# A change to a kernel

A Trainium2 kernel in raw Bass. Each change is traced through the code before it is run; then its result is given, and at the end why.

## The kernel

This version passes the check below. Parts that the changes do not touch are left out, as marked.

~~~python
from contextlib import ExitStack
import numpy as np
import concourse.bass as bass
from concourse import mybir
F32 = mybir.dt.float32
BF16 = mybir.dt.bfloat16
U32 = mybir.dt.uint32
I32 = mybir.dt.int32
U8 = mybir.dt.uint8
ALU = mybir.AluOpType
ACT = mybir.ActivationFunctionType
AX = mybir.AxisListType
P = 128
BATCH, SEQ, D = 32, 64, 256
TOK = BATCH * SEQ
NT = TOK // P
# ... lines 17 to 19 left out
NE, TOPK = 8, 2
F0 = 1024
M1 = 512
GT = TOPK * NT + NE - 1
PH, PKEYS, PDK = 8, 64, 128
PE_N = PKEYS * PKEYS
# ... lines 26 to 30 left out
NC, G2, SUB = PE_N // P, 2 * P, 16
# ... lines 32 to 42 left out
        self.sem, self.n = sem, 0
    def up(self):
        self.n += 1
        return self.sem, 1
class Space:
    pass
def bcast(a, names, shape, /, **sizes):
    return a.rearrange(names, **sizes).to_broadcast(shape)
def memory(nc, root):
    m = Space()
    def sb(name, shape, dt=F32):
# ... lines 54 to 61 stand in the diff
    m.iota8 = sb("iota8", [P, NT, NE])
    m.iotag = sb("iotag", [P, GT, NE])
    m.b1c = sb("b1c", [P, NE, F0 // P])
    m.m1c = sb("m1c", [P, NE, M1 // P])
    m.m2c = sb("m2c", [P, NE, M1 // P])
    m.ybias = sb("ybias", [P, NE, D])
    m.cond1 = sb("cond1", [COND + 2, BATCH])
    m.gg1 = sb("gg1", [COND + 2, NE])
    m.rw = sb("rw", [P, KD, NE])
    m.wgw = sb("wgw", [P, KD, NE])
# ... lines 72 to 74 left out
    m.gate = sb("gate", [P, NT, TOPK])
    m.slots = sb("slots", [P, TOPK, NT], U32)
# ... lines 77 to 84 left out
    m.tokens4 = sb("tokens4", [P, 4 * D])
    m.weights = sb("weights", [P, NE * REG])
    m.hmask = sb("hmask", [P, 8, 1])
    mask4 = sb("mask4", [P, SEQ // 4], U32)
    m.mask4, m.mask8 = mask4, mask4[:, :].bitcast(U8)
    m.mneg = sb("mneg", [P, 1, SEQ])
    m.valid = sb("valid", [P, 3])
    m.mx = sb("mx", [P, 2, HEADS])
    m.nmx = sb("nmx", [P, 2, HEADS])
    m.rsum = sb("rsum", [P, 2, HEADS])
    m.rinv = sb("rinv", [P, 2, HEADS])
    m.ssq = sb("ssq", [P, NT])
    m.rms = sb("rms", [P, NT])
# ... lines 98 to 104 stand in the diff
    m.idx8 = sb("idx8", [P, NT, 8], U32)
    m.ntile = sb("ntile", [P, NE])
    m.upto_e = sb("upto_e", [P, NE])
    m.base_e = sb("base_e", [P, NE])
    m.thr = sb("thr", [P, NE, 16])
    m.sums = sb("sums", [P, NT, NE])
    m.slot_r = sb("slot_r", [P, TOPK, NT])
    m.slot_t = sb("slot_t", [P, TOPK, NT])
    m.slot_f = sb("slot_f", [P, TOPK, NT])
    m.te = sb("te", [P, GT, NE])
# ... lines 115 to 121 stand in the diff
        def carve(*shape):
            nonlocal at
            n = int(np.prod(shape))
            piece, at = m.weights[:, at:at + n], at + n
            if len(shape) == 1:
                return piece
            names = " ".join(f"d{j}" for j in range(len(shape)))
            return piece.rearrange(f"p ({names}) -> p {names}", **{f"d{j}": shape[j] for j in range(len(shape))})
        return carve
    carve = carver((NE - NA) * REG)
# ... lines 132 to 138 left out
    m.prb = [carve(HEADS, SEQ), by_head(m.tokens4[:, :])]
# ... lines 140 to 145 left out
    m.gmod = m.tokens4[:, 0:2 * D].rearrange("p (n d) -> p n d", n=2)
    m.xnt = m.tokens4[:, 2 * D:].rearrange("p (n c t) -> p n c t", n=2, c=KD)
# ... lines 148 to 151 left out
    m.rows_hot = [m.hs[k][:, :].bitcast(BF16).rearrange("p (i j) -> p i j", j=P) for k in range(TOPK)]
    m.tiles_hot = [m.ht[k][:, 0:3 * NT * GT // 2].bitcast(BF16).rearrange("p (m i j) -> p m i j", m=3, j=GT) for k in range(TOPK)]
# ... lines 154 to 157 left out
    m.hid = carve(NC, G2)
    m.hidf = m.hid.rearrange("p c t -> p (c t)")
# ... lines 160 to 163 left out
    m.up = carve(NC, D)
    m.wkey = carve(KD, 2 * PH * PKEYS)
    m.xnT = carve(KD, TOK)
    m.placed = carve(P * SUB // 2).bitcast(BF16).rearrange("p (t a) -> p t a", t=SUB)
    m.iota_hi = m.iotag[:, :, :].rearrange("p j e -> p (j e)")[:, 0:NC * SUB // 2].bitcast(BF16).rearrange("p (a t) -> p a t", t=SUB)
    m.iota_lo = m.iotap[:, 0:P // 2].bitcast(BF16)
    attf = m.att[:, :, :].rearrange("p n d -> p (n d)")
    m.lo, m.hi, m.hw = [], [], []
    for n in range(2):
        o = n * 2048
# ... lines 174 to 180 stand in the diff
    m.w16 = s0[:, 512:640]
    m.j16 = s0[:, 640:768].bitcast(U32)
    m.packs = s1[:, 0:384]
    m.di = s1[:, 384:512].bitcast(BF16).rearrange("p (s m h) -> p s m h", s=2, m=16)
    m.key_f = s1[:, 512:768]
    m.i1h = s1[:, 768:832].bitcast(BF16)
    m.i2h = s1[:, 832:896].bitcast(BF16)
    m.q_h = s1[:, 896:960].bitcast(BF16)
    m.cand = m.ybias_f[:, 0:432].rearrange("p (h j) -> p h j", h=PH)
    m.cand2 = m.ybias_f[:, 432:864].rearrange("p (h j) -> p h j", h=PH)
# ... lines 191 to 195 left out
    m.prod2 = m.rest.bitcast(BF16).rearrange("p (m n) -> p m n", m=16)
# ... lines 197 to 199 left out
    m.wpart = [m.xg[1 + n][:, 0:P * 3 // 2].bitcast(BF16).rearrange("p (a n) -> p a n", a=3) for n in range(2)]
# ... lines 201 to 205 left out
consts hmask_ready vbd_zero iotax_ready
ld_wq ld_wkvo ld_xt0 ld_xt1 ld_mask ld_x ld_small ld_w0 ld_w1 ld_rows ld_bias ld_keys ld_down ld_up
qk_proj qk_copied kbd_made v_proj v_copied scored masked nmx_ready exps_done rsum_read probs_ready
turned_p pts_copied weighed ots_copied out_proj att_kept squared
ssq_scaled sqrt_done ones_set cond_wide mod_done att_modulated att_turned xnt_copied logits_done
score_ready summed counted placed rows_ready inverse_summed slots_ready tiles_ready inverse_ready gate_diff gate_exp gate_ready
ld_first0 ld_first1 ld_first2 ld_second0 ld_second1 ld_second2 ld_second3
ld_xg0 ld_xg1 ld_xg2 st_ys0 st_ys1
x_turned xgt_copied h_done bcol_ready h_gelu y_done ys_ready
ld_mix0 ld_mix1 ld_mix2 ld_mix3 ld_mix4 ld_mix5 ld_mix6 ld_mix7 mixed
# ... lines 216 to 222 stand in the diff
    return {n: root.enter_context(nc.semaphore(n)) for n in SEMAPHORES}
def constants_pool(e, m, s, own):
    e.memset(m.ident[:, :], 0.0).then_inc(*own.up())
    e.wait_ge(own.sem, own.n)
    e.affine_select(out=m.ident[:, :], in_=m.ident[:, :], compare_op=ALU.not_equal,
                    fill=1.0, base=0, pattern=[[-1, P]], channel_multiplier=1)
    e.memset(m.ones[:, :], 1.0).then_inc(*own.up())
    e.wait_ge(own.sem, own.n)
    e.affine_select(out=m.lower[:, :], in_=m.ones[:, :], compare_op=ALU.is_gt,
                    fill=0.0, base=0, pattern=[[1, P]], channel_multiplier=-1)
# ... lines 233 to 255 left out
def loads_sp(e, m, s, io):
# ... lines 257 to 265 left out
    e.dma_start(m.x_sb[:, :, :], io["x"].rearrange("(n p) d -> p n d", p=P)).then_inc(s["ld_x"], 16)
    small = 0
    for dst, src in ((m.rw[:, :, :], rows(io["routerT"])), (m.wgw[:, :, :], rows(io["wg_W"])),
# ... lines 269 to 272 left out
                     (m.ybias[:, :, :], bcast(io["b2"], "(a e) d -> a e d", [P, NE, D], a=1)),
# ... lines 274 to 287 left out
def attention_pe(e, m, s):
    banks, ident = m.banks, m.ident
# ... lines 290 to 297 left out
    def queries_keys(g, part):
        w, c = (m.wq, m.wk)[part // KD], part % KD
        b = projection_bank("qk_copied", 4 * g + part + 1)
        if part == 0:
# ... lines 302 to 304 left out
        if g == 0 and part == KD:
# ... lines 306 to 355 left out
    for part in range(4):
        queries_keys(0, part)
# ... lines 358 to 360 left out
    for part in range(3):
        queries_keys(1, part)
# ... lines 363 to 376 left out
def attention_dve(e, m, s, own):
    banks = m.banks
    e.wait_ge(s["ld_mask"], 32)
    e.tensor_scalar(m.mneg[:, 0, :], m.mask8, -BIG, None, ALU.mult)
    e.tensor_scalar(m.scm[0][:, 0, :], m.mask8, -1.0, 1.0, ALU.mult, ALU.add).then_inc(*own.up())
# ... lines 382 to 386 left out
    e.tensor_tensor(m.valid[:, 2:3], m.valid[:, 0:1], m.valid[:, 1:2], ALU.mult).then_inc(*own.up())
    e.wait_ge(own.sem, own.n)
    e.wait_ge(s["hmask_ready"], 1)
    def keys(i):
# ... lines 391 to 394 left out
        for bb in range(2):
            t0 = tl + bb * SEQ
            for c in range(KD):
                q = e.tensor_tensor(m.kbd[bb][:, c, :, :], m.kt[g % 2][:, c:c + 1, t0:t0 + SEQ].to_broadcast([P, 8, SEQ]),
                                    m.hmask[:, :, :].to_broadcast([P, 8, SEQ]), ALU.mult)
        q.then_inc(s["kbd_made"], 1)
    def values(i):
        for bb in range(2):
# ... lines 403 to 409 left out
            for par in range(2):
                half = slice(par * SEQ, (par + 1) * SEQ)
                q = e.tensor_copy(m.vbd[i % 3][bb][half, :, par * DH:(par + 1) * DH],
                                  banks[half, vb, 0:P].rearrange("p (h d) -> p h d", h=8))
# ... lines 414 to 427 left out
    def exponents(i):
# ... lines 429 to 432 left out
        e.tensor_tensor(m.scm[n], banks[:, B_S:B_S + 2, :].rearrange("p a (h t) -> p (a h) t", h=8),
                        m.mneg[:, :, :].to_broadcast([P, HEADS, SEQ]), ALU.add).then_inc(s["masked"], 1)
# ... lines 435 to 437 left out
        e.tensor_scalar(m.nmx[:, n, :], m.mx[:, n, :], -(DH ** -0.5), None, ALU.mult).then_inc(s["nmx_ready"], 1)
# ... lines 439 to 443 left out
    def normalise(i):
# ... lines 445 to 448 left out
        e.tensor_scalar(m.rinv[:, n, :], m.rinv[:, n, :], m.valid[:, 2:3], None, ALU.mult).then_inc(*own.up())
        e.wait_ge(own.sem, own.n)
        e.tensor_tensor(m.prb[n], m.prb[n], bcast(m.rinv[:, n, :], "p (h o) -> p h o", [P, HEADS, SEQ], o=1),
                        ALU.mult).then_inc(s["probs_ready"], 1)
# ... lines 453 to 473 left out
def attention_act(e, m, s, own):
    banks = m.banks
    turn = 0
    def take_projection(g, part):
        dst, c = (m.qt, m.kt)[part // KD], part % KD
        e.wait_ge(s["qk_proj"], 4 * g + part + 1)
        if g >= 2 and part == 0:
            e.wait_ge(s["scored"], 4 * (g - 2) + 4)
        e.copy(dst[g % 2][:, c, :], banks[:, PROJ[turn % 2], :]).then_inc(s["qk_copied"], 1)
# ... lines 483 to 492 left out
    def take_turned(i):
# ... lines 494 to 496 left out
        e.copy(m.pts[:, 0:4, :].rearrange("p h t -> p (h t)"), banks[:, B_T, :])
        e.copy(m.pts[:, 4:8, :].rearrange("p h t -> p (h t)"), banks[:, B_T + 1, :]).then_inc(s["pts_copied"], 1)
# ... lines 499 to 503 left out
    for part in range(4):
        turn += 1
        take_projection(0, part)
    turn += 4
    exponentials(0)
    for part in range(3):
        turn += 1
        take_projection(1, part)
# ... lines 512 to 523 left out
def scale_sums_dve(e, s, dst, src, eps, own):
    e.tensor_scalar(dst, src, 1.0 / D, eps, ALU.mult, ALU.add).then_inc(s["ssq_scaled"], 1)
# ... lines 526 to 533 left out
    banks = m.banks
# ... lines 535 to 564 left out
def modulation_dve(e, m, s, own):
    banks = m.banks
# ... lines 567 to 573 left out
    for i in range(NT):
        n = i % 2
        e.wait_ge(s["mod_done"], i + 1)
        e.scalar_tensor_tensor(m.gmod[:, n, :], banks[:, n, D:2 * D], 1.0, m.rsbc[:, :], ALU.add, ALU.mult).then_inc(*own.up())
        e.wait_ge(own.sem, own.n)
        e.scalar_tensor_tensor(m.att[:, i, :], m.att[:, i, :], m.rms[:, i:i + 1], m.gmod[:, n, :],
                               ALU.mult, ALU.mult).then_inc(*own.up())
        e.wait_ge(own.sem, own.n)
        e.tensor_tensor(m.att[:, i, :], m.att[:, i, :], banks[:, n, 0:D], ALU.add).then_inc(s["att_modulated"], 1)
    e.wait_ge(s["logits_done"], NT)
    e.tensor_copy(m.logit[:, :, :].rearrange("p a b -> p (a b)"), banks[:, 4, 0:NT * NE]).then_inc(s["score_ready"], 1)
def modulation_act(e, m, s, own):
    def widen(i):
# ... lines 587 to 589 left out
        e.copy(m.condx[0:COND + 1, n, :].rearrange("p (b s) -> p b s", b=2),
               bcast(m.silu1[:, 2 * i:2 * i + 2], "p (b s) -> p b s", [COND + 1, 2, SEQ], s=1)).then_inc(s["cond_wide"], 1)
# ... lines 592 to 598 left out
    for i in range(NT):
# ... lines 600 to 605 left out
        e.copy(m.xnt[:, n, :, :].rearrange("p c t -> p (c t)"), m.banks[:, 2 + n, 0:2 * P]).then_inc(s["xnt_copied"], 1)
# ... lines 607 to 610 left out
def route_dve(e, m, s, r, own):
    banks, score = m.banks, m.logit
# ... lines 613 to 622 left out
    for k in range(TOPK):
        q = e.tensor_tensor(m.onehot[:, k, :, :], m.iota8[:, :, :], m.idx8[:, :, k:k + 1].to_broadcast([P, NT, NE]), ALU.is_equal)
    q.then_inc(*own.up())
    e.wait_ge(own.sem, own.n)
    e.tensor_tensor(m.both[:, :, :], m.onehot[:, 0, :, :], m.onehot[:, 1, :, :], ALU.add).then_inc(*own.up())
    e.wait_ge(own.sem, own.n)
    src = m.both[:, :, :]
    for w, dst in zip((1, 2, 4, 8), (m.before[:, :, :], m.sums[:, :, :]) * 2):
        e.tensor_copy(dst[:, 0:w, :], src[:, 0:w, :])
        e.tensor_tensor(dst[:, w:, :], src[:, w:, :], src[:, 0:NT - w, :], ALU.add).then_inc(*own.up())
# ... lines 633 to 636 left out
    e.tensor_tensor(m.thr[:, :, :], bcast(banks[:, 5, 0:NE], "p (a o) -> p a o", [P, NE, 16], o=1), m.iota16[:, :, :],
                    ALU.is_gt).then_inc(*own.up())
    e.wait_ge(own.sem, own.n)
    e.tensor_reduce(m.ntile[:, :], m.thr[:, :, :], AX.X, ALU.add).then_inc(*own.up())
    e.wait_ge(own.sem, own.n)
    src = m.ntile[:, :]
    for w, dst in zip((1, 2, 4), (m.upto_e[:, :], m.base_e[:, :], m.upto_e[:, :])):
        e.tensor_copy(dst[:, 0:w], src[:, 0:w])
        e.tensor_tensor(dst[:, w:], src[:, w:], src[:, 0:NE - w], ALU.add).then_inc(*own.up())
# ... lines 646 to 649 left out
    e.tensor_tensor(m.te[:, :, :], m.iotag[:, :, :], bcast(m.upto_e[:, :], "p (o a) -> p o a", [P, GT, NE], o=1),
# ... lines 651 to 654 left out
    e.scalar_tensor_tensor(m.sums[:, :, :], bcast(m.base_e[:, :], "p (o a) -> p o a", [P, NT, NE], o=1), float(P),
                           banks[:, 4, 0:NT * NE].rearrange("p (n k) -> p n k", k=NE), ALU.mult, ALU.add).then_inc(*own.up())
    placed = own.n
    e.wait_ge(own.sem, tiles_past)
    e.tensor_reduce(m.te_f[:, :], m.te[:, :, :], AX.X, ALU.add).then_inc(*own.up())
    tiles_counted = own.n
    e.wait_ge(own.sem, placed)
    for k in range(TOPK):
        q = e.tensor_tensor(m.onehot[:, k, :, :], m.onehot[:, k, :, :], m.sums[:, :, :], ALU.mult)
# ... lines 664 to 668 left out
    e.tensor_reduce(m.slot_f[:, :, :], m.onehot[:, :, :, :], AX.X, ALU.add).then_inc(*own.up())
    e.wait_ge(own.sem, own.n)
    e.tensor_copy(m.slots[:, :, :], m.slot_f[:, :, :]).then_inc(s["slots_ready"], 1)
    e.tensor_scalar(m.slot_t[:, :, :], m.slot_f[:, :, :], 1.0 / P, 0.5 / P - 0.5, ALU.mult, ALU.add).then_inc(*own.up())
    e.wait_ge(own.sem, own.n)
    e.tensor_scalar(m.slot_t[:, :, :], m.slot_t[:, :, :], ROUND, None, ALU.add).then_inc(*own.up())
    e.wait_ge(own.sem, own.n)
    e.tensor_scalar(m.slot_t[:, :, :], m.slot_t[:, :, :], -ROUND, None, ALU.add).then_inc(*own.up())
    e.wait_ge(own.sem, own.n)
    e.scalar_tensor_tensor(m.slot_r[:, :, :], m.slot_t[:, :, :], -float(P), m.slot_f[:, :, :], ALU.mult, ALU.add).then_inc(*own.up())
    e.wait_ge(own.sem, own.n)
    by_tile = lambda a: bcast(a, "p (i o) -> p i o", [P, NT, GT], o=1)
    for k in range(TOPK):
        rows, tiles = m.rows_hot[k], m.tiles_hot[k]
        e.tensor_tensor(tiles[:, 0, :, :], bcast(m.iotag[:, :, 0], "p (o j) -> p o j", [P, NT, GT], o=1),
                        by_tile(m.slot_t[:, k, :]), ALU.is_equal).then_inc(*own.up())
        e.tensor_tensor(rows, bcast(m.iotap[:, :], "p (o j) -> p o j", [P, NT, P], o=1),
                        bcast(m.slot_r[:, k, :], "p (i o) -> p i o", [P, NT, P], o=1), ALU.is_equal)
        e.wait_ge(own.sem, own.n)
        e.tensor_scalar(tiles[:, 1, :, :], tiles[:, 0, :, :], m.token_p[:, 0:1], None, ALU.mult)
        e.tensor_tensor(tiles[:, 2, :, :], tiles[:, 0, :, :], by_tile(m.token_t[:, :]), ALU.mult).then_inc(s["rows_ready"], 1)
    e.wait_ge(s["inverse_summed"], r + 1)
    e.tensor_copy(m.inverse[:, :], banks[:, 6, 0:GT]).then_inc(s["inverse_ready"], 1)
def route_pe(e, m, s, r):
    banks = m.banks
    e.wait_ge(s["summed"], r + 1)
    e.matmul(banks[:, 5, 0:NE], m.ones[:, :], m.sums[:, NT - 1, :], start=True, stop=True).then_inc(s["counted"], 1)
    e.matmul(banks[:, 4, 0:NT * NE], m.lower[:, :], m.both[:, :, :].rearrange("p a b -> p (a b)"), start=True, stop=False)
    e.matmul(banks[:, 4, 0:NT * NE], m.ones[:, :], m.before[:, :, :].rearrange("p a b -> p (a b)"), start=False, stop=True
             ).then_inc(s["placed"], 1)
    for k in range(TOPK):
        e.wait_ge(s["rows_ready"], TOPK * r + k + 1)
        for i in range(NT):
            for part in (1, 2):
                q = e.matmul(banks[:, 6, 0:GT], m.rows_hot[k][:, i, :], m.tiles_hot[k][:, part, i, :],
                             start=(k == 0 and i == 0 and part == 1), stop=(k == 1 and i == NT - 1 and part == 2))
# ... lines 705 to 721 left out
def experts0_pe(e, m, s):
    banks = m.banks
# ... lines 724 to 730 left out
    def outputs(j):
        x = expert_of(e, m, j)
        by = B_Y + j % 2
        e.wait_ge(s["h_gelu"], j + 1)
        if j > 1:
            e.wait_ge(s["ys_ready"], j - 1)
        for c in range(F0 // P):
            q = e.matmul(banks[:, by, 0:D], m.ht[j % 2][:, c * P:(c + 1) * P], m.weights[:, bass.ds(x * REG + 2048 + c * D, D)],
                         start=(c == 0), stop=(c == F0 // P - 1))
        q.then_inc(s["y_done"], 1)
# ... lines 741 to 743 left out
    for j in range(GT):
# ... lines 745 to 749 left out
        for half in range(2):
            for c in range(4 * half, 4 * half + 4):
                for k in range(KD):
                    q = e.matmul(banks[:, B_H + 2 * (j % 2) + half, (c % 4) * P:(c % 4 + 1) * P], w[:, k, c * P:(c + 1) * P],
# ... lines 754 to 759 left out
        else:
            outputs(j - 1)
    outputs(GT - 1)
def experts0_dve(e, m, s, own):
    banks = m.banks
# ... lines 765 to 769 left out
    def outputs(j):
        x = expert_of(e, m, j)
        e.wait_ge(s["y_done"], j + 1)
        if j > 1:
            e.wait_ge(s[f"st_ys{j % 2}"], 16 * (j // 2))
        e.tensor_tensor(m.ys[j % 2][:, :], banks[:, B_Y + j % 2, 0:D], m.ybias_f[:, bass.ds(x * D, D)], ALU.add).then_inc(s["ys_ready"], 1)
    e.wait_ge(s["tiles_ready"], 1)
    inputs(0)
    for j in range(GT):
# ... lines 779 to 784 left out
        if j > 0:
            outputs(j - 1)
    outputs(GT - 1)
def experts0_act(e, m, s):
    banks = m.banks
    for j in range(GT):
# ... lines 791 to 794 left out
        for c in range(8):
            if c % 4 == 0:
                e.wait_ge(s["h_done"], 2 * j + c // 4 + 1)
            q = e.activation(m.ht[n][:, c * P:(c + 1) * P], banks[:, B_H + 2 * n + c // 4, (c % 4) * P:(c % 4 + 1) * P],
                             ACT.Gelu, bias=m.bcol[:, n, c:c + 1])
        q.then_inc(s["h_gelu"], 1)
def store_ys_sp(e, m, s, j, ready):
    e.wait_ge(s[ready], j + 1)
    e.dma_start(m.rows_out[j * P:(j + 1) * P, :], m.ys[j % 2][:, :]).then_inc(s[f"st_ys{j % 2}"], 16)
# ... lines 804 to 819 left out
def mix_pool(e, m, s, bufs, r):
    for n in range(2):
        e.wait_ge(s[f"st_ys{n}"], 16 * YS_STORES[n] * (r + 1))
    for i in range(NT):
        for k in range(TOPK):
            n = (i * TOPK + k) % 8
# ... lines 826 to 829 left out
def mix_landed(e, s, i, k, r):
    n = (i * TOPK + k) % 8
    e.wait_ge(s[f"ld_mix{n}"], 16 * (4 * r + i // 4 + 1))
def gates0_dve(e, m, s, own):
    e.tensor_tensor(m.slot_f[:, 0, :], m.top8[:, :, 1], m.top8[:, :, 0], ALU.subtract).then_inc(s["gate_diff"], 1)
    e.wait_ge(s["gate_exp"], 1)
    e.tensor_scalar(m.slot_f[:, 0, :], m.slot_f[:, 1, :], 1.0, None, ALU.add).then_inc(*own.up())
# ... lines 837 to 839 left out
    e.tensor_tensor(m.gate[:, :, 1], m.gate[:, :, 0], m.slot_f[:, 1, :], ALU.mult).then_inc(*own.up())
# ... lines 841 to 843 left out
def mix0_dve(e, m, s, own):
    for c in range(KD):
        q = e.tensor_scalar(m.wgr[:, c, :], m.wgw[:, c, :], m.rmsw[:, c:c + 1], None, ALU.mult)
# ... lines 847 to 849 left out
    for i in range(NT):
        mix_landed(e, s, i, 0, 0)
        e.scalar_tensor_tensor(m.x_sb[:, i, :], m.mixb[(2 * i) % 8], m.gate[:, i, 0:1], m.x_sb[:, i, :], ALU.mult, ALU.add
# ... lines 853 to 855 left out
        e.scalar_tensor_tensor(m.x_sb[:, i, :], m.mixb[(2 * i + 1) % 8], m.gate[:, i, 1:2], m.x_sb[:, i, :], ALU.mult, ALU.add
                               ).then_inc(s["mixed"], 1)
def mix0_sp(e, m, s, io):
# ... lines 859 to 861 left out
    store_rows_sp(e, m, s, m.x_sb, "mixed", 0)
    e.wait_ge(s["ys_ready"], GT)
    e.dma_start(m.ybias[:, :, :], bcast(io["m3"], "(a e) d -> a e d", [P, NE, D], a=1)).then_inc(s["ld_bias"], 16)
def gating_pe(e, m, s):
    banks = m.banks
# ... lines 867 to 875 left out
    for i in range(NT):
# ... lines 877 to 882 left out
        for c in range(KD):
            q = e.transpose(banks[:, 2 + n, c * P:(c + 1) * P], m.x_sb[:, i, c * P:(c + 1) * P], m.ident[:, :])
# ... lines 885 to 888 left out
def gating_act(e, m, s):
    for n in range(2):
        e.wait_ge(s[f"st_ys{n}"], 16 * YS_STORES[n])
    for i in range(NT):
# ... lines 893 to 896 left out
        e.activation(m.ys[n][:, :], m.x_sb[:, i, :], ACT.Square, accum_out=m.ssq[:, i:i + 1]).then_inc(s["squared"], 1)
        if i > 1:
            e.wait_ge(s["gate_soft"], i - 1)
        e.copy(m.condx[:, n, :].rearrange("p (b s) -> p b s", b=2),
               bcast(m.cond1[:, 2 * i:2 * i + 2], "p (b s) -> p b s", [COND + 2, 2, SEQ], s=1)).then_inc(s["cond_gate"], 1)
# ... lines 902 to 904 left out
        e.copy(m.xnt[:, n, :, :].rearrange("p c t -> p (c t)"), m.banks[:, 2 + n, 0:2 * P]).then_inc(s["xnt_copied"], 1)
# ... lines 906 to 908 left out
def gating_dve(e, m, s, own):
    banks, score = m.banks, m.logit
    rows8 = lambda a: bcast(a, "p (n o) -> p n o", [P, NT, NE], o=1)
# ... lines 912 to 916 left out
    e.tensor_tensor(score[:, :, :], by8(4), rows8(m.rms[:, :]), ALU.mult).then_inc(*own.up())
    e.wait_ge(own.sem, own.n)
    e.wait_ge(s["gate_soft"], NT)
    e.tensor_tensor(score[:, :, :], score[:, :, :], by8(5), ALU.add).then_inc(*own.up())
# ... lines 921 to 925 left out
    e.tensor_reduce(m.smx[:, :], score[:, :, :], AX.X, ALU.add).then_inc(*own.up())
# ... lines 927 to 929 left out
    e.tensor_tensor(score[:, :, :], score[:, :, :], rows8(m.smx[:, :]), ALU.mult).then_inc(s["score_ready"], 1)
# ... lines 931 to 938 left out
def experts1_pe(e, m, s):
    banks = m.banks
# ... lines 941 to 959 left out
    for j in range(GT + 2):
# ... lines 961 to 969 left out
        if j >= 2:
# ... lines 971 to 976 left out
            for c in range(M1 // P):
                q = e.matmul(banks[:, A_Y + m2, 0:D], m.ht[m2][:, M1 + c * P:M1 + (c + 1) * P],
                             m.weights[:, bass.ds(x * REG + 3072 + c * D, D)], start=(c == 0), stop=(c == M1 // P - 1))
            q.then_inc(s["y1_done"], 1)
        if 1 <= j <= GT:
# ... lines 982 to 984 left out
            hidden(j - 1, A_H2 + m1, lambda k: m.ht[m1][:, k * P:(k + 1) * P], M1 // P, 1024, "h2_done")
def experts1_dve(e, m, s, own):
    banks = m.banks
# ... lines 988 to 994 left out
    for j in range(GT + 2):
# ... lines 996 to 1005 left out
        if j >= 2:
# ... lines 1007 to 1012 left out
            e.tensor_tensor(m.ys[m2][:, :], banks[:, A_Y + m2, 0:D], m.ybias_f[:, bass.ds(x * D, D)], ALU.add
                            ).then_inc(s["ys1_ready"], 1)
        if 1 <= j <= GT:
# ... lines 1016 to 1019 left out
            for c in range(4):
                q = e.tensor_scalar(m.ht[m1][:, M1 + c * P:M1 + (c + 1) * P], banks[:, A_H2 + m1, c * P:(c + 1) * P],
                                    m.bcol[:, m1, 4 + c:5 + c], 0.0, ALU.add, ALU.max)
            q.then_inc(s["h2_relu"], 1)
def experts1_act(e, m, s):
    banks = m.banks
    for j in range(GT):
# ... lines 1027 to 1031 left out
        for c in range(4):
            q = e.activation(m.ht[n][:, c * P:(c + 1) * P], banks[:, A_H1 + n, c * P:(c + 1) * P], ACT.Relu, bias=m.bcol[:, n, c:c + 1])
# ... lines 1034 to 1040 left out
def experts1_sp(e, m, s, io):
    e.wait_ge(s["tiles_ready"], 2)
    for j in range(FIRST1):
        load_first1(e, m, s, io, j)
    for j in range(GT):
        if FIRST1 <= j + FIRST1 - 1 < GT and j > 0:
            e.wait_ge(s["h2_done"], j)
            load_first1(e, m, s, io, j + FIRST1 - 1)
        if j == 2 * NT - 1:
            e.wait_ge(s["y1_done"], 2 * NT)
# ... lines 1051 to 1060 stand in the diff
WEIGHTS_AT = (3, 5, 7, 8, 9, 10, 11, 12)
def norms_pe(e, m, s):
    banks = m.banks
    e.wait_ge(s["ld_keys"], 32)
    e.wait_ge(s["xbt_copied"], GT)
    e.wait_ge(s["h1_relu"], GT)
    e.wait_ge(s["h2_relu"], GT)
    for c in range(KD):
        for half in range(2):
            for g in range(8):
                q = e.matmul(banks[:, 2 * c + half, g * PKEYS:(g + 1) * PKEYS], m.wqp[:, half * 8 + g, c * P:(c + 1) * P],
                             m.keyp[:, half * 8 + g, :], start=True, stop=True)
            q.then_inc(s["wkey_done"], 1)
# ... lines 1074 to 1081 stand in the diff
        for c in range(KD):
            q = e.transpose(banks[:, 4 + i % 2, c * P:(c + 1) * P], m.att[:, i, c * P:(c + 1) * P], m.ident[:, :])
        q.then_inc(s["n_turned"], 1)
def norms_act(e, m, s):
    for c in range(KD):
        for half in range(2):
            e.wait_ge(s["wkey_done"], 2 * c + half + 1)
            e.copy(m.wkey[:, c, half * 512:(half + 1) * 512], m.banks[:, 2 * c + half, :]).then_inc(s["wkey_copied"], 1)
    for n in range(2):
        e.wait_ge(s[f"st_ys{n}"], 2 * 16 * YS_STORES[n])
# ... lines 1092 to 1094 left out
            e.wait_ge(s["n_turned"], i + 1)
            for c in range(KD):
                x = e.activation(m.xnT[:, c, i * P:(i + 1) * P], m.banks[:, 4 + i % 2, c * P:(c + 1) * P],
                                 ACT.Copy, scale=m.normw[:, c:c + 1])
            x.then_inc(s["xn_ready"], 1)
    for i in range(NT):
        e.wait_ge(s["mixed"], NT + i + 1)
        if i > 1:
            e.wait_ge(s["squared"], 2 * NT + i - 1)
        e.activation(m.ys[i % 2][:, :], m.att[:, i, :], ACT.Square, accum_out=m.ssq[:, i:i + 1]).then_inc(s["squared"], 1)
# ... lines 1105 to 1112 stand in the diff
    def edges():
        e.wait_ge(s["y1_done"], GT)
        for k in range(16):
            e.memset(m.ta[:, k, :], float(FIRST[k]))
            e.memset(m.tm[:, k, :], float(k))
            e.memset(m.td[:, k, :], float(FIRST[k] - FIRST[k - 1]) if k else 0.0).then_inc(*own.up())
        e.wait_ge(own.sem, own.n)
    def group(q):
        e.wait_ge(s["squared"], 2 * NT + 4 * q + 4)
        scale_sums_dve(e, s, m.rms[:, 4 * q:4 * q + 4], m.ssq[:, 4 * q:4 * q + 4], 1e-5, own)
        invert_dve(e, s, m.rms[:, 4 * q:4 * q + 4], 3 + q, own)
        for i in range(4 * q, 4 * q + 4):
            e.tensor_scalar(m.att[:, i, :], m.att[:, i, :], m.rms[:, i:i + 1], None, ALU.mult).then_inc(s["scaled_n"], 1)
    edges()
    for i in range(NT):
        mix_landed(e, s, i, 0, 1)
        e.tensor_scalar(m.att[:, i, :], m.mixb2[(2 * i) % 8], m.gate[:, i, 0:1], None, ALU.mult).then_inc(*own.up())
        e.wait_ge(own.sem, own.n)
        mix_landed(e, s, i, 1, 1)
        e.scalar_tensor_tensor(m.att[:, i, :], m.mixb2[(2 * i + 1) % 8], m.gate[:, i, 1:2], m.att[:, i, :], ALU.mult, ALU.add
# ... lines 1133 to 1145 left out
        else:
            e.dma_start(m.up[:, o // P:(o + PART) // P, :], io["up"][o:o + PART, :].rearrange("(c p) n -> p c n", p=P)
                        ).then_inc(s["ld_up"], 16)
def iotax_pool(e, m, s):
    e.wait_ge(s["y1_done"], GT)
    e.iota(m.iota_hi, [[1, NC], [0, SUB]], base=0, channel_multiplier=0, allow_small_or_imprecise_dtypes=True)
    e.iota(m.iota_lo, [[1, P]], base=0, channel_multiplier=0, allow_small_or_imprecise_dtypes=True).then_inc(s["iotax_ready"], 1)
def similar_pe(e, m, s, i, half):
    k = 2 * i + half
    if k == 0:
# ... lines 1156 to 1161 stand in the diff
                     start=(c == 0), stop=(c == KD - 1))
# ... lines 1163 to 1171 stand in the diff
        first, marked, second = [], [], []
        for g in range(n):
            e.max(vals(g)[:, 0:8], src[:, g, :]).then_inc(*own.up())
            first.append(own.n)
            yield
        for g in range(n):
            e.wait_ge(own.sem, first[g])
            e.max_index(idxs(g)[:, 0:8], vals(g)[:, 0:8], src[:, g, :])
            yield
        for g in range(n):
# ... lines 1182 to 1186 left out
            e.max(vals(g)[:, 8:16], spare[:, g, :]).then_inc(*own.up())
            second.append(own.n)
            yield
        for g in range(n):
            e.wait_ge(own.sem, second[g])
            q = e.max_index(idxs(g)[:, 8:16], vals(g)[:, 8:16], spare[:, g, :])
            if g < n - 1:
                yield
        q.then_inc(*own.up())
        yield
# ... lines 1197 to 1203 stand in the diff
        sh = [P, PH, na, nb]
        q = e.tensor_tensor(m.cand[:, :, FIRST[a0]:FIRST[a0 + na]].rearrange("p h (a b) -> p h a b", a=na),
                            bcast(tp[:, :, 0, a0:a0 + na], "p h (a o) -> p h a o", sh, o=1),
                            bcast(tp[:, :, 1, 0:nb], "p h (o b) -> p h o b", sh, o=1), ALU.add)
    q.then_inc(*own.up())
    paired = own.n
    e.tensor_copy(m.key_f, m.topi).then_inc(s["sims_taken"], 1)
    e.wait_ge(s["sims_taken"], i + 1)
    kf = m.key_f.rearrange("p (h s m) -> p s m h", h=PH, s=2)
    for half in range(2):
        e.tensor_copy(m.di[:, half, 0, :], kf[:, half, 0, :])
        q = e.tensor_tensor(m.di[:, half, 1:16, :], kf[:, half, 1:16, :], kf[:, half, 0:15, :], ALU.subtract)
# ... lines 1216 to 1222 left out
    if i > 0:
        e.wait_ge(s["packs_turned"], i)
    e.tensor_scalar(m.packs[:, 0:P].rearrange("p (r h) -> p r h", h=PH), turned(m.w16), 0.0, None, ALU.max)
    by_rank = lambda a: a.rearrange("p m (r h) -> p m r h", h=PH)
    every_rank = lambda a: bcast(a, "p m (o h) -> p m o h", [P, 16, 16, PH], o=1)
    def compare(position, edge):
        e.tensor_tensor(by_rank(m.cmp), bcast(position, "p (o r h) -> p o r h", [P, 16, 16, PH], o=1, h=PH),
                        every_rank(edge), ALU.is_ge).then_inc(*own.up())
    def products(dst, steps):
        e.tensor_tensor(by_rank(dst), by_rank(m.cmp), every_rank(steps), ALU.mult).then_inc(*own.up())
        return own.n
    def halve(src, dst, w, ready):
        e.wait_ge(own.sem, ready)
        if w > 1:
            e.tensor_tensor(dst[:, 0:w, :], src[:, 0:2 * w:2, :], src[:, 1:2 * w:2, :], ALU.add).then_inc(*own.up())
        else:
            e.tensor_tensor(dst, src[:, 0, :], src[:, 1, :], ALU.add).then_inc(*own.up())
# ... lines 1240 to 1259 left out
    e.tensor_scalar(m.q_h, m.i1h, float(PKEYS // 2), None, ALU.is_ge).then_inc(*own.up())
# ... lines 1261 to 1266 left out
    e.scalar_tensor_tensor(m.packs[:, P:2 * P], m.q_h, -float(PKEYS // 2), m.i1h, ALU.mult, ALU.add)
# ... lines 1268 to 1275 left out
    e.scalar_tensor_tensor(m.packs[:, 2 * P:3 * P], m.q_h, float(PKEYS), m.i2h, ALU.mult, ALU.add).then_inc(s["packs_ready"], 1)
def rest_parts_dve(e, m, s, own, i):
    wpart = m.wpart[i % 2]
    e.wait_ge(s["turn_copied"], i + 1)
    e.tensor_tensor(m.wres[:, 0, :], m.banks[:, B_TR, 0:P], wpart[:, 0, :], ALU.subtract).then_inc(s["rest_taken"], 1)
    yield
    e.wait_ge(s["rest_taken"], i + 1)
    e.tensor_copy(wpart[:, 1, :], m.wres[:, 0, :]).then_inc(*own.up())
# ... lines 1284 to 1286 left out
    e.tensor_tensor(m.wres[:, 1, :], m.wres[:, 0, :], wpart[:, 1, :], ALU.subtract).then_inc(*own.up())
    made = own.n
    yield
    e.wait_ge(own.sem, made)
    e.tensor_copy(wpart[:, 2, :], m.wres[:, 1, :]).then_inc(s["kept"], 1)
def advance(work, n):
    for _ in range(n):
        next(work, None)
def keyed_pe(e, m, s):
    banks = m.banks
    def outputs(i, q):
        if q == 0:
# ... lines 1299 to 1308 stand in the diff
        k = NQ * i + q
        b = B_HID + k % 2
        if k == 0:
            e.wait_ge(s["ld_down"], 16 * SPLIT)
            e.wait_ge(s["wkey_copied"], 4)
            e.wait_ge(s["xn_ready"], NT)
        if k > 1:
            e.wait_ge(s["gelu_done"], k - 1)
        for h in range(CQ):
            for c in range(KD):
                x = e.matmul(banks[:, b, h * P:(h + 1) * P], m.downT[:, c, (CQ * q + h) * P:(CQ * q + h + 1) * P],
                             m.xnT[:, c, i * P:(i + 1) * P], start=(c == 0), stop=(c == KD - 1))
# ... lines 1321 to 1326 stand in the diff
            x = e.transpose(banks[:, B_TR, k * P:(k + 1) * P], m.packs[:, k * P:(k + 1) * P], m.ident[:, :])
# ... lines 1328 to 1351 stand in the diff
                if k == TURN_AT:
# ... lines 1353 to 1358 stand in the diff
    banks = m.banks
    def gelu(i, q):
        k, slot = NQ * i + q, slice(i % 2 * P, (i % 2 + 1) * P)
        e.wait_ge(s["hid_done"], k + 1)
        if i > 1:
            e.wait_ge(s[f"out{i % 2}_done"], NQ * (i // 2 - 1) + q + 1)
        elif k == 0:
            e.wait_ge(s["mixed"], 2 * NT)
        e.activation(m.hid[:, CQ * q:CQ * (q + 1), slot], banks[:, B_HID + k % 2, :].rearrange("p (c t) -> p c t", c=CQ),
                     ACT.Gelu).then_inc(s["gelu_done"], 1)
    def place(i, k):
        step = NS * i + k
        e.wait_ge(s["turn_copied"], i + 1)
        if step > 0:
            e.wait_ge(s["lo_made"], step)
        e.copy(m.placed, bcast(m.turn[i % 2][:, 1, k * SUB:(k + 1) * SUB], "p (t o) -> p t o", [P, SUB, P], o=1)
               ).then_inc(s["lo_places"], 1)
    def turn_over(i):
        e.wait_ge(s["packs_turned"], i + 1)
        if i > 1:
# ... lines 1379 to 1386 stand in the diff
    for i in range(NT):
        for k in range(NS):
            if k + 2 < NS:
# ... lines 1390 to 1401 stand in the diff
        n, step = k % 2, NS * i + k
        cols = slice(k * SUB, (k + 1) * SUB)
        e.wait_ge(s["kept"], i + 1)
        if step == 0:
            e.wait_ge(s["iotax_ready"], 1)
            e.wait_ge(s["n_turned"], NT)
# ... lines 1408 to 1430 stand in the diff
    rest = rest_parts_dve(e, m, s, own, 0)
    for _ in rest:
        advance(selections[1], 6)
    for k in range(2):
        spread(0, k)
    for i in range(NT):
# ... lines 1437 to 1443 stand in the diff
                spread(i, k + 2)
            elif i + 1 < NT:
                advance(rest, 9)
                spread(i + 1, k + 2 - NS)
            if k < len(NEXT_QUOTA) and i + 1 < NT:
# ... lines 1449 to 1454 stand in the diff
    for i in range(NT):
        e.wait_ge(s["out_added"], i + 1)
        e.dma_start(out[i * P:(i + 1) * P, :], m.x_sb[:, i, :]).then_inc(s["ld_store"], 16)
    e.wait_ge(s["ld_store"], 16 * NT)
def build(nc, io, out):
    with ExitStack() as root:
        m, s = memory(nc, root), semaphores(nc, root)
        dve, act, pool = Own(s["dve_own"]), Own(s["act_own"]), Own(s["pool_own"])
        smalls = loads_sp(nc.sync, m, s, io)
        def pool_program(e):
            constants_pool(e, m, s, pool)
            experts0_pool(e, m, s)
            mix_pool(e, m, s, m.mixb, 0)
# ... lines 1468 to 1473 stand in the diff
            e.wait_ge(s["logits_done"], NT)
            for x in range(NE - NA, NE):
                load_last0(e, m, s, io, x)
            experts0_sp(e, m, s, io)
            mix0_sp(e, m, s, io)
            experts1_sp(e, m, s, io)
            norms_sp(e, m, s, io)
            keyed_sp(e, m, s, out)
        def pe_program(e):
# ... lines 1483 to 1518 left out
def layout(i):
    A = {k: np.asarray(v) for k, v in i.items()}
    x = A["x"].reshape(TOK, D)
    def cols(b):
        return b.reshape(NE, -1, P).transpose(2, 0, 1)
    order = np.arange(PE_N).reshape(2, PKEYS // 2, PKEYS).transpose(1, 0, 2).reshape(-1)
    wv = A["L0_cond_Wv"].T.reshape(D, HEADS // 2, 2, DH)
    d = dict(
# ... lines 1527 to 1530 left out
        routerT=A["L0_ffn_router_w"].T, w1T=A["L0_ffn_w1"].transpose(0, 2, 1), b1=cols(A["L0_ffn_b1"]),
# ... lines 1532 to 1534 left out
        W1=A["L1_cond_W1"], m1=cols(A["L1_cond_b1"]), W2=A["L1_cond_W2"], m2=cols(A["L1_cond_b2"]),
        W3=A["L1_cond_W3"], m3=A["L1_cond_b3"], norm_w=A["L1_ffn_norm_w"].reshape(KD, P).T,
        wqp=A["L1_ffn_wq"].reshape(D, 2 * PH, PDK).transpose(2, 1, 0),
        keysT=A["L1_ffn_keys"].transpose(3, 0, 2, 1).reshape(PDK, 2 * PH, PKEYS),
# ... lines 1539 to 1552 left out
~~~

## The check

Each version is built for the chip and then run in the instruction-level simulator with its race detector on. The run must end, and the outputs must be finite and agree with the reference within bounds. A version can fail by a data race, a semaphore race, a deadlock, NaN or inf, wrong values, a read of memory that it has not written, or a refusal by the build. The simulator fills memory that was never written with NaN and refuses most reads of bytes that still belong to an earlier tile. The race detector takes semaphore waits and drains, with what follows from them, as order. Queue order serves between TensorE's matmuls and transposes, except in the row-tile case below; on another engine it does not order a compute instruction's write after an earlier compute instruction's read, whatever the distance. It also counts as data races, when nothing orders them, two engines on one PSUM bank and 32-partition quadrant, reads included; two matmuls from different row tiles of one tiling mode into one bank and quadrant; and two Pool instructions in which different Q7 cores both read or both write the same 16 partitions, the cores being counted from each operand's start partition. A wait on an engine's compute instruction covers its earlier compute instructions. Most reads of SBUF or PSUM bytes last written under another tensor's name are refused, padding included.

## Change 1, to the kernel above

~~~diff
--- before.py
+++ after.py
@@ -54,8 +54,8 @@
         return root.enter_context(nc.sbuf_tensor(name, shape, dt))
     m.banks = root.enter_context(nc.psum_tensor("banks", [P, 8, 512], F32))
     m.ident = sb("ident", [P, P])
-    m.lower = sb("lower", [P, P])
-    m.ones = sb("ones", [P, P])
+    routing = sb("routing", [P, 2 * P + TOPK * NT * NE])
+    m.lower, m.ones = routing[:, 0:P], routing[:, P:2 * P]
     m.x_sb = sb("x_sb", [P, NT, D])
     m.att = sb("att", [P, NT, D])
     m.iota16 = sb("iota16", [P, NE, 16])
@@ -98,7 +98,7 @@
     m.silu1 = sb("silu1", [COND + 1, BATCH])
     m.condx = sb("condx", [COND + 2, 2, P])
     m.logit = sb("logit", [P, NT, NE])
-    m.onehot = sb("onehot", [P, TOPK, NT, NE])
+    m.onehot = routing[:, 2 * P:].rearrange("p (k n e) -> p k n e", k=TOPK, n=NT)
     m.both = sb("both", [P, NT, NE])
     m.before = sb("before", [P, NT, NE])
     m.top8 = sb("top8", [P, NT, 8])
@@ -115,7 +115,8 @@
     m.te_f = sb("te_f", [P, GT])
     m.ht = [sb(f"ht{n}", [P, 1024]) for n in range(2)]
     m.xg = [sb(f"xg{n}", [P, D]) for n in range(3)]
-    m.ys = [sb(f"ys{n}", [P, D]) for n in range(2)]
+    ys = sb("ys", [P, 2 * D])
+    m.ys = [ys[:, n * D:(n + 1) * D] for n in range(2)]
     m.bcol = sb("bcol", [P, 2, 8])
     m.smx = sb("smx", [P, NT])
     def carver(at):
@@ -174,7 +175,8 @@
         m.lo.append(attf[:, o:o + 1024].bitcast(BF16).rearrange("p (t a) -> p t a", t=SUB))
         m.hi.append(attf[:, o + 1024:o + 1280].bitcast(BF16).rearrange("p (a t) -> p a t", t=SUB))
         m.hw.append(attf[:, o + 1280:o + 2048].bitcast(BF16).rearrange("p (m a t) -> p m a t", m=3, t=SUB))
-    m.sims, m.rest = [m.ht[0][:, :], m.tokens4[:, :]], m.ht[1][:, :]
+    m.sims, m.rest = m.ht[0][:, :], m.ht[1][:, :]
+    m.g_parts = [[m.tokens4[:, 0:512], m.tokens4[:, 512:1024]], [ys[:, :], routing[:, :]]]
     s0, s1 = m.hs[0][:, :], m.hs[1][:, :]
     m.top = s0[:, 0:256]
     m.topi = s0[:, 256:512].bitcast(U32)
@@ -216,7 +218,7 @@
 wgr_ready cond_gate x1_turned smx_ready gate_soft
 xb_turned xbt_copied h1_done h1_relu h2_done h2_relu y1_done ys1_ready bcol1_ready
 wkey_done wkey_copied scaled_n n_turned xn_ready
-sims_done sims_copied sims_taken packs_ready packs_turned w_copied turn_copied rest_taken kept lo_places lo_made hot_ready g_done weighed_hid
+sims_done sims_copied sims_taken packs_ready packs_turned w_copied turn_copied rest_taken kept lo_places lo_made hi_ready hot_ready parts_hot g_copied g_summed g_done weighed_hid
 hid_done gelu_done out0_done out1_done out_added ld_store
 """.split()
 def semaphores(nc, root):
@@ -1051,10 +1053,10 @@
             e.dma_start(m.wqp, io["wqp"]).then_inc(s["ld_keys"], 16)
             e.dma_start(m.keyp, io["keysT"]).then_inc(s["ld_keys"], 16)
         store_ys_sp(e, m, s, j, "ys1_ready")
-B_SIM, B_HID, B_G, B_OUT, B_TR = 0, 1, 3, 5, 7
+B_SIM, B_HID, B_G, B_OUT, B_TR = 0, 1, 3, 7, 0
 NQ, NS = 8, P // SUB
 CQ = NC // NQ
-SIMILAR_AT = (2, 3)
+SIMILAR_AT = (3, 4)
 TURN_AT = 5
 NEXT_QUOTA = (24, 24, 6, 6, 200)
 LATER_QUOTA = (0, 0, 0, 0, 0, 24, 24, 24)
@@ -1074,8 +1076,8 @@
     e.wait_ge(s["ys1_ready"], GT)
     for i in range(NT):
         if i == 4:
-            for half in range(4):
-                similar_pe(e, m, s, half // 2, half % 2)
+            for half in range(2):
+                similar_pe(e, m, s, 0, half)
         e.wait_ge(s["scaled_n"], i + 1)
         if i > 1:
             e.wait_ge(s["xn_ready"], i - 1)
@@ -1105,8 +1107,8 @@
         if i % 4 == 0 and i:
             group(i // 4 - 1)
             if i == 4:
-                for half in range(4):
-                    similar_act(e, m, s, half // 2, half % 2)
+                for half in range(2):
+                    similar_act(e, m, s, 0, half)
     group(NT // 4 - 1)
 def norms_dve(e, m, s, own, selection):
     e.tensor_copy(m.gate[:, :, :], m.top8[:, :, 0:TOPK])
@@ -1156,6 +1158,8 @@
         e.wait_ge(s["wkey_copied"], 4)
     else:
         e.wait_ge(s["sims_copied"], k)
+    if i > 1:
+        e.wait_ge(s["rest_taken"], i - 1)
     e.wait_ge(s["xn_ready"], i + 1)
     for c in range(KD):
         q = e.matmul(m.banks[:, B_SIM, :], m.xnT[:, c, i * P:(i + 1) * P], m.wkey[:, c, half * 512:(half + 1) * 512],
@@ -1163,9 +1167,9 @@
     q.then_inc(s["sims_done"], 1)
 def similar_act(e, m, s, i, half):
     e.wait_ge(s["sims_done"], 2 * i + half + 1)
-    if i > 1:
-        e.wait_ge(s["sims_taken"], i - 1)
-    e.copy(m.sims[i % 2][:, half * 512:(half + 1) * 512], m.banks[:, B_SIM, :]).then_inc(s["sims_copied"], 1)
+    if i > 0:
+        e.wait_ge(s["sims_taken"], i)
+    e.copy(m.sims[:, half * 512:(half + 1) * 512], m.banks[:, B_SIM, :]).then_inc(s["sims_copied"], 1)
 def select_dve(e, m, s, own, i):
     def top16(vals, idxs, src, spare):
         n = src.shape[1]
@@ -1197,7 +1201,7 @@
         return own.n
     e.wait_ge(s["sims_copied"], 2 * i + 2)
     picked = yield from top16(lambda g: m.top[:, g * 16:(g + 1) * 16], lambda g: m.topi[:, g * 16:(g + 1) * 16],
-                              m.sims[i % 2].rearrange("p (g k) -> p g k", k=PKEYS), m.rest.rearrange("p (g k) -> p g k", k=PKEYS))
+                              m.sims.rearrange("p (g k) -> p g k", k=PKEYS), m.rest.rearrange("p (g k) -> p g k", k=PKEYS))
     e.wait_ge(own.sem, picked)
     tp = m.top.rearrange("p (h s r) -> p h s r", h=PH, s=2)
     for a0, na, nb in BLOCKS:
@@ -1299,10 +1303,10 @@
             e.wait_ge(s["weighed_hid"], NS * (i + 1))
             if i == 0:
                 e.wait_ge(s["ld_up"], 16 * SPLIT)
-            if i > 1:
-                e.wait_ge(s["out_added"], i - 1)
+            if i > 0:
+                e.wait_ge(s["out_added"], i)
         for c in range(CQ * q, CQ * (q + 1)):
-            x = e.matmul(banks[:, B_OUT + i % 2, 0:D], m.hid[:, c, i % 2 * P:(i % 2 + 1) * P], m.up[:, c, :],
+            x = e.matmul(banks[:, B_OUT, 0:D], m.hid[:, c, i % 2 * P:(i % 2 + 1) * P], m.up[:, c, :],
                          start=(c == 0), stop=(c == NC - 1))
         x.then_inc(s[f"out{i % 2}_done"], 1)
     def hidden(i, q):
@@ -1321,6 +1325,7 @@
         x.then_inc(s["hid_done"], 1)
     def turn_over(i):
         e.wait_ge(s["packs_ready"], i + 1)
+        e.wait_ge(s["sims_copied"], 2 * min(i + 2, NT))
         if i > 0:
             e.wait_ge(s["rest_taken"], i)
         for k in range(3):
@@ -1328,24 +1333,29 @@
         x.then_inc(s["packs_turned"], 1)
     def spread(i, k, tokens):
         n, step = k % 2, NS * i + k
+        g = banks[:, B_G + 2 * n:B_G + 2 * n + 2, :].rearrange("p b f -> p (b f)")
         if tokens[0] == 0:
             e.wait_ge(s["hot_ready"], step + 1)
+            e.wait_ge(s["parts_hot"], step + 1)
             if step > 1:
-                e.wait_ge(s["weighed_hid"], step - 1)
+                e.wait_ge(s["g_copied"], step - 1)
         for t in tokens:
-            for part in range(3):
-                x = e.matmul(banks[:, B_G + n, t * NC:(t + 1) * NC], m.lo[n][:, t, :], m.hw[n][:, part, :, t],
-                             start=(part == 0), stop=(part == 2))
+            e.matmul(g[:, 2 * t * NC:2 * (t + 1) * NC], m.lo[n][:, t, :], m.hw[n][:, 0:2, :, t], start=True, stop=False)
+            x = e.matmul(g[:, (2 * t + 1) * NC:2 * (t + 1) * NC], m.lo[n][:, t, :], m.hw[n][:, 2, :, t], start=False, stop=True)
         if t == SUB - 1:
             x.then_inc(s["g_done"], 1)
     for q in range(NQ):
         hidden(0, q)
+    for half in range(2):
+        similar_pe(e, m, s, 1, half)
     turn_over(0)
     for i in range(NT):
         for k in range(NS):
             spread(i, k, range(0, SUB // 2))
-            if i > 0:
-                outputs(i - 1, k)
+            if k > 0 and i > 0:
+                outputs(i - 1, k - 1)
+            elif k == 0 and i > 1:
+                outputs(i - 2, NQ - 1)
             spread(i, k, range(SUB // 2, SUB))
             if i + 1 < NT:
                 hidden(i + 1, k)
@@ -1353,6 +1363,7 @@
                     turn_over(i + 1)
             if i + 2 < NT and k in SIMILAR_AT:
                 similar_pe(e, m, s, i + 2, SIMILAR_AT.index(k))
+    outputs(NT - 2, NQ - 1)
     for q in range(NQ):
         outputs(NT - 1, q)
 def keyed_act(e, m, s):
@@ -1379,8 +1390,19 @@
             e.wait_ge(s["weighed_hid"], NS * (i - 1))
         e.copy(m.wpart[i % 2][:, 0, :], banks[:, B_TR, 0:P])
         e.copy(m.turn[i % 2].rearrange("p a n -> p (a n)"), banks[:, B_TR, P:3 * P]).then_inc(s["turn_copied"], 1)
-    for q in range(NQ):
+    def take_parts(i, k):
+        n, step = k % 2, NS * i + k
+        g = banks[:, B_G + 2 * n:B_G + 2 * n + 2, :].rearrange("p b f -> p (b f)").rearrange("p (t m c) -> p m t c", m=2, c=NC)
+        e.wait_ge(s["g_done"], step + 1)
+        if step > 1:
+            e.wait_ge(s["weighed_hid"], step - 1)
+        for part in range(2):
+            x = e.copy(m.g_parts[n][part].rearrange("p (c t) -> p t c", t=SUB), g[:, part, :, :])
+        x.then_inc(s["g_copied"], 1)
+    for q in range(NQ - 1):
         gelu(0, q)
+    for half in range(2):
+        similar_act(e, m, s, 1, half)
     turn_over(0)
     place(0, 0)
     place(0, 1)
@@ -1390,12 +1412,35 @@
                 place(i, k + 2)
             elif i + 1 < NT:
                 place(i + 1, k + 2 - NS)
-            if i + 1 < NT:
-                gelu(i + 1, k)
-                if k == TURN_AT:
-                    turn_over(i + 1)
+            if k == 0:
+                gelu(i, NQ - 1)
+            elif i + 1 < NT:
+                gelu(i + 1, k - 1)
+            take_parts(i, k)
+            if i + 1 < NT and k == TURN_AT:
+                turn_over(i + 1)
             if i + 2 < NT and k in SIMILAR_AT:
                 similar_act(e, m, s, i + 2, SIMILAR_AT.index(k))
+def keyed_pool(e, m, s):
+    def other_parts(i, k):
+        n, cols = k % 2, slice(k * SUB, (k + 1) * SUB)
+        e.wait_ge(s["hi_ready"], NS * i + k + 1)
+        e.tensor_tensor(m.hw[n][:, 1:3, :, :], bcast(m.hi[n], "p (o a) t -> p o a t", [P, 2, NC, SUB], o=1),
+                        bcast(m.wpart[i % 2][:, 1:3, cols], "p m (o t) -> p m o t", [P, 2, NC, SUB], o=1), ALU.mult
+                        ).then_inc(s["parts_hot"], 1)
+    def sum_parts(i, k):
+        one, other = m.g_parts[k % 2]
+        e.wait_ge(s["g_copied"], NS * i + k + 1)
+        e.tensor_tensor(one, one, other, ALU.add).then_inc(s["g_summed"], 1)
+    other_parts(0, 0)
+    other_parts(0, 1)
+    for i in range(NT):
+        for k in range(NS):
+            if k + 2 < NS:
+                other_parts(i, k + 2)
+            elif i + 1 < NT:
+                other_parts(i + 1, k + 2 - NS)
+            sum_parts(i, k)
 def keyed_dve(e, m, s, own, selections):
     banks = m.banks
     def spread(i, k):
@@ -1408,23 +1453,22 @@
         elif step > 1:
             e.wait_ge(s["g_done"], step - 1)
         e.tensor_tensor(m.hi[n], m.iota_hi, bcast(m.turn[i % 2][:, 0, cols], "p (o t) -> p o t", [P, NC, SUB], o=1),
-                        ALU.is_equal).then_inc(*own.up())
+                        ALU.is_equal).then_inc(s["hi_ready"], 1)
         e.wait_ge(s["lo_places"], step + 1)
         e.tensor_tensor(m.lo[n], m.placed, bcast(m.iota_lo, "p (o a) -> p o a", [P, SUB, P], o=1), ALU.is_equal
                         ).then_inc(s["lo_made"], 1)
-        e.wait_ge(own.sem, own.n)
-        e.tensor_tensor(m.hw[n], bcast(m.hi[n], "p (o a) t -> p o a t", [P, 3, NC, SUB], o=1),
-                        bcast(m.wpart[i % 2][:, :, cols], "p m (o t) -> p m o t", [P, 3, NC, SUB], o=1), ALU.mult
-                        ).then_inc(s["hot_ready"], 1)
+        e.wait_ge(s["hi_ready"], step + 1)
+        e.tensor_tensor(m.hw[n][:, 0, :, :], m.hi[n], bcast(m.wpart[i % 2][:, 0, cols], "p (o t) -> p o t", [P, NC, SUB], o=1),
+                        ALU.mult).then_inc(s["hot_ready"], 1)
     def weigh(i, k):
         t0 = (i % 2) * P + k * SUB
-        e.wait_ge(s["g_done"], NS * i + k + 1)
+        e.wait_ge(s["g_summed"], NS * i + k + 1)
         e.wait_ge(s["gelu_done"], NQ * (i + 1))
         e.tensor_tensor(m.hid[:, :, t0:t0 + SUB], m.hid[:, :, t0:t0 + SUB],
-                        banks[:, B_G + k % 2, :].rearrange("p (t c) -> p c t", c=NC), ALU.mult).then_inc(s["weighed_hid"], 1)
+                        m.g_parts[k % 2][0].rearrange("p (c t) -> p c t", t=SUB), ALU.mult).then_inc(s["weighed_hid"], 1)
     def add_out(i):
         e.wait_ge(s[f"out{i % 2}_done"], NQ * (i // 2 + 1))
-        e.tensor_tensor(m.x_sb[:, i, :], m.x_sb[:, i, :], banks[:, B_OUT + i % 2, 0:D], ALU.add).then_inc(s["out_added"], 1)
+        e.tensor_tensor(m.x_sb[:, i, :], m.x_sb[:, i, :], banks[:, B_OUT, 0:D], ALU.add).then_inc(s["out_added"], 1)
     for kind in selections[0]:
         if kind == "chain":
             advance(selections[1], 6)
@@ -1437,7 +1481,10 @@
         if i + 1 < NT:
             rest = rest_parts_dve(e, m, s, own, i + 1)
         for k in range(NS):
-            weigh(i, k)
+            if k > 0:
+                weigh(i, k - 1)
+            elif i > 0:
+                weigh(i - 1, NS - 1)
             if k == 0 and i > 1:
                 add_out(i - 2)
             if k + 2 < NS:
@@ -1449,6 +1496,7 @@
                 advance(selections[i + 1], NEXT_QUOTA[k])
             if i + 2 < NT:
                 advance(selections[i + 2], LATER_QUOTA[k])
+    weigh(NT - 1, NS - 1)
     add_out(NT - 2)
     add_out(NT - 1)
 def keyed_sp(e, m, s, out):
@@ -1468,6 +1516,7 @@
             experts1_pool(e, m, s)
             mix_pool(e, m, s, m.mixb2, 1)
             iotax_pool(e, m, s)
+            keyed_pool(e, m, s)
         def sp_program(e):
             attention_sp(e, m, s, io)
             store_rows_sp(e, m, s, m.att, "att_modulated", 0)
~~~

### Trace

1. Hunks in order.
   - `routing` [P, 512] replaces `lower`, `ones`, `onehot`.
   - `ys` becomes one [P, 512] tensor.
   - `m.sims` is now one buffer in `ht[0]`. `g_parts` takes both halves of `tokens4`, plus `ys` and `routing`.
   - Four semaphores are added: `hi_ready`, `parts_hot`, `g_copied`, `g_summed`.
   - Banks: SIM and TR 0, HID 1-2, G 3-6, OUT 7. `SIMILAR_AT` is (3, 4).
   - The norms phase does similarities for tile 0 only. `similar_pe` and `similar_act` waits change.
   - PE: one OUT bank, a `sims_copied` wait in `turn_over`, two matmuls per token in `spread`, outputs one step later.
   - ACT: `take_parts`, and gelu one step later. A Pool program is added. DVE: `hw` part 0 only, and weigh one step later.

2. Shapes. `routing` is 256 + 2·16·8 = 512 wide, and NC·SUB = 32·16 = 512, so every `g_parts` piece matches. Total SBUF is unchanged. The old names are slices of one tensor, so no byte is read under another tensor's name. `m.onehot` splits 256 into 2, 16, 8, as its users index it. Closed.

3. Does a G group cross a bank? Token t writes columns 64t to 64t+63: t=7 ends at 511, t=8 starts at 512, t=15 ends at 1023. No matmul crosses. The first, `start=True`, writes part 0 to columns 64t..64t+31 and part 1 to 64t+32..64t+63; the second, `start=False`, adds part 2 onto the last 32. The Trainium skill's PSUM page says `first_mm` clears bits over the whole bank, not data; the next token's start therefore leaves finished sums intact, and the second matmul finds its bits set. The first 32 columns see no `stop=True`, but the same page says `last_mm` has no observable effect on hardware. The ACT read view "p (t m c) -> p m t c" recovers [P, 16, 32] per part. Values are part 0 + (part 1 + part 2), as wanted.

4. Pool operands. `other_parts` reads `hi` and `wpart`, writes `hw`: all SBUF bf16, with three free dims [2, 32, 16]. `sum_parts` is an in-place fp32 add in SBUF. No PSUM operand, and every operand starts at partition 0. Legal.

5. Is `hw[n][:, 1:3]` overwritten while PE reads it? DVE waits `g_done` >= step-1 before writing `hi`; Pool waits `hi_ready` >= step+1. At step 2, `g_done` >= 1 means step 0 has finished, and Pool inherits that. In reverse, DVE rewrites `hi[n]` after `g_done`, which PE signals after `parts_hot`, so Pool's read is over. The `wpart` parts 1 and 2 reach Pool through DVE's wait on `kept` before `hi_ready`. ACT rewrites `wpart` for tile i after `weighed_hid` >= 8(i-1), which follows `g_summed`, `g_copied`, `g_done` and `parts_hot` for tile i-2. Closed.

6. G banks and the `g_parts` buffers. PE at step s waits `g_copied` >= s-1: step 2 needs step 0 copied. ACT's `take_parts` waits `weighed_hid` >= s-1, so both Pool's reads and DVE's read of step s-2 are past. Pool waits `g_copied` >= s+1 and DVE waits `g_summed` >= s+1. First use: the `ys` squares of the norms phase reach DVE through `squared`, then PE through `scaled_n`, and ACT again through `g_done`. PE's reads of `ones` and `lower` precede in the PE queue; DVE's `onehot` reads precede its later signals. `tokens4` already held tile 1's similarities earlier than this. Banks 4 and 5 were last read by the ACT copies behind `xn_ready`; `hidden` waits for NT of them.

7. Bank 0 holds both similarities and turned packs. PE order: similar(1), turn_over(0), then at i=0 similar(2) at k=3,4 and turn_over(1) at k=5. turn_over(0) waits `sims_copied` 4. Similar(2) waits `rest_taken` 1, which follows `turn_copied` 1, so both the ACT and DVE reads are done. turn_over(1) waits 6, and similar(2) supplies copies 5 and 6. At i=14, turn_over(15) waits 2·min(17,16)=32, the full total. ACT and DVE reads of bank 0 are separated by the same chain.

8. The single `sims` buffer. Similar_act(i+2) at (i,3) waits `sims_taken` i+2, from selection i+1. That selection reaches it by DVE (i,4) at the latest, where the quota is 200. Can DVE reach (i,4) while ACT stands at (i,3)? `take_parts(i,3)` comes before `similar_act`, so `weigh(i,3)` can run. DVE's spread at (i,4) needs `g_done` 8i+5. PE's similar half 0 at (i,3) waits only on older copies and `rest_taken` i+1, made at DVE (i-1,6); spread(i,4) then needs `g_copied` 8i+3, already given. No cycle.
   At the start, ACT waits `sims_taken` 1 before tile 1's copies, while DVE advances `selections[1]`, which first waits `sims_copied` 4, on "chain" yields of selection 0. Those yields are in left-out lines. The printed `top16` yields carry no kind, which suits chain yields after `sims_taken`; a small uncertainty remains.

9. Gelu and hidden. ACT does gelu(0,0..6), and PE's hidden(0,7) needs `gelu_done` 6: met. PE (i,1), hidden(i+1,1), needs gelu(i,7), done at ACT (i,0). Gelu(i,7) for i>1 needs outputs(i-2,7), issued by PE at (i,0) between the spread halves; the first half needs `g_copied` 8i-1, step 8i-2, already taken. `weigh(i,0)` at DVE (i,1) needs `gelu_done` 8(i+1), supplied at ACT (i,0). Closed.

10. One OUT bank. At i=2,k=0 PE finishes outputs(0,7) and DVE runs weigh(1,7), then add_out(0). At k=1 outputs(1,0) needs `weighed_hid` 16 and `out_added` 1: met. At the end PE runs outputs(14,7), DVE weigh(15,7) and add_out(14), which waits `out0_done` 64; outputs(15,0) needs `weighed_hid` 128 and `out_added` 15; add_out(15) follows with `out1_done` 64. Counts agree.

11. Pool order. At step s it runs other_parts(s+2), then sum_parts(s). other_parts(s+2) needs `hi_ready` s+3, made in DVE iteration s after weigh(s-1), which needs `g_summed` s, supplied by Pool's previous iteration. DVE's wait there is `g_done` s+1: PE step s, with `parts_hot` s+1 already given. No cycle. The last trip is other_parts(15,7) at step 125, then sums to 127.

12. Weighing. The riskiest new access is PE and ACT/DVE sharing bank 0; `e.wait_ge(s["rest_taken"], i - 1)` and the `sims_copied` wait in `turn_over` close it. What remains is the unseen position of the chain yields and the check's view of a group whose second matmul covers half the columns. Neither shows a fault, so the forecast is a pass, with a start-up deadlock as the main doubt.

Verdict before the run: it passes the check (chance of passing: 80 in 100).

### Result

The version passed the check. It also gave the right result on a Trainium2 chip.

## Why change 1 passed

A near version failed with a data race:

~~~text
PsumBankConflict: PSUM bank conflict (core 0): DVE READ(banks) and the earlier PE WRITE(banks) both use PSUM bank 7, partitions 0-31, and nothing orders them: the earlier instruction is PE instruction #4046 and engine DVE is only synchronized with PE instructions through #3975.
Prior Instruction I-11598 :  PE Matmult out=[dt.float32@banks_set+3840:[[4096, 128], [1, 256]]] in=[dt.float32@weights_set+17920:[[32768, 128], [1, 256]], dt.float32@weights_set+1664:[[32768, 128], [1, 128]]] start_tensor_calc=False stop_tensor_calc=False tile_size=(128, 128) tile_position=(0, 0) 
[cut]
~~~

From that version to this one:

~~~diff
--- before.py
+++ after.py
@@ -1304,8 +1304,8 @@
             if i == 0:
                 e.wait_ge(s["ld_up"], 16 * SPLIT)
-            if i > 1:
-                e.wait_ge(s["out_added"], i - 1)
+            if i > 0:
+                e.wait_ge(s["out_added"], i)
         for c in range(CQ * q, CQ * (q + 1)):
-            x = e.matmul(banks[:, B_OUT, i % 2 * D:(i % 2 + 1) * D], m.hid[:, c, i % 2 * P:(i % 2 + 1) * P], m.up[:, c, :],
+            x = e.matmul(banks[:, B_OUT, 0:D], m.hid[:, c, i % 2 * P:(i % 2 + 1) * P], m.up[:, c, :],
                          start=(c == 0), stop=(c == NC - 1))
         x.then_inc(s[f"out{i % 2}_done"], 1)
@@ -1469,5 +1469,5 @@
     def add_out(i):
         e.wait_ge(s[f"out{i % 2}_done"], NQ * (i // 2 + 1))
-        e.tensor_tensor(m.x_sb[:, i, :], m.x_sb[:, i, :], banks[:, B_OUT, i % 2 * D:(i % 2 + 1) * D], ALU.add).then_inc(s["out_added"], 1)
+        e.tensor_tensor(m.x_sb[:, i, :], m.x_sb[:, i, :], banks[:, B_OUT, 0:D], ALU.add).then_inc(s["out_added"], 1)
     for kind in selections[0]:
         if kind == "chain":
@@ -1486,5 +1486,5 @@
             elif i > 0:
                 weigh(i - 1, NS - 1)
-            if k == 1 and i > 1:
+            if k == 0 and i > 1:
                 add_out(i - 2)
             if k + 2 < NS:
~~~

The single output bank 7 is the place most easily broken. PE accumulates tile i there while DVE may still be reading tile i-1.

For q=0, `outputs` now executes `if i > 0:` and `e.wait_ge(s["out_added"], i)`. That count means `add_out(i - 1)` has finished reading before the first matmul of tile i. Later matmuls follow in PE's queue. In the other direction, `add_out` waits `out0_done` or `out1_done`, posted by the final matmul group.

The near version gave odd and even tiles separate 256-column halves of bank 7 and waited only for `out_added` i-1, which leaves `add_out(i - 1)` unordered. Its message names a PE write at `banks_set+3840`, and 3840 = 7·512 + 256, the odd half. The DVE read is the even tile's `add_out`: in this phase only `add_out` reads bank 7, and an odd tile's `add_out` is ordered with the odd tiles' matmuls by `out1_done` and `out_added`.

Disjoint columns do not help. The check's text and the PSUM page both decide by bank and 32-partition quadrant, and the message reports this pair as unordered.

Elsewhere, bank 0 is kept safe by the `rest_taken` and `sims_copied` waits. G buffers are kept safe by `g_copied`, `g_summed` and `weighed_hid`.

The trace in hindsight. The forecast was right. Step 10 covers the decisive bank 7: `outputs(1,0)` needs `out_added` 1, and `outputs(15,0)` needs 15. It checks counts, though, and does not say that the wait prevents a bank conflict. Step 12 ranks bank 0 as riskiest; the near run points to bank 7.

Step 8 is false in "waits only on older copies and `rest_taken` i+1". `similar_pe` also runs `e.wait_ge(s["xn_ready"], i + 1)`, which for tile i+2 is `xn_ready` i+3. This is already met, since `hidden` waited for NT. Step 8 also errs in letting DVE reach the 200 quota of (i,4) while ACT stands in `similar_act` at (i,3). DVE's `spread(i, 6)` comes before that quota and waits `lo_places` 8i+7, which ACT posts only at (i,4). A selection that needed the quota of (i,4) for its `sims_taken` would therefore deadlock. What avoids this is that `sims_taken` i+2 comes earlier: for i > 0, `LATER_QUOTA` gives selection i+1 72 advances in iteration i-1, and `NEXT_QUOTA` gives 60 more by (i,3).

Step 8's chain yields rested on left-out lines. The pass settles that start-up does not deadlock, and that the check accepts the group whose second matmul covers half the columns.

To carry over. When two alternating accumulators are merged from two PSUM banks into one, raise the wait so that the previous tile's read is finished before the next tile's first matmul; separate column halves of a bank do not replace that wait.
